# A change to a kernel

A Trainium2 kernel in raw Bass. Each change is traced through the code before it is run; then its result is given, and at the end why.

## The inputs

The reference program's inputs, by name, type and shape:

~~~text
x: float32 [50000, 128]
src: int32 [62500]
dst: int32 [62500]
L0_gnn_Wl: float32 [128, 128]
L0_gnn_bl: float32 [128]
L0_gnn_Wr: float32 [128, 128]
L0_gnn_br: float32 [128]
L1_gnn_W_msg: float32 [128, 128]
L1_gnn_b_msg: float32 [128]
L1_gnn_w_ih: float32 [384, 128]
L1_gnn_w_hh: float32 [384, 128]
L1_gnn_b_ih: float32 [384]
L1_gnn_b_hh: float32 [384]
L1_gnn_ln_gamma: float32 [128]
L1_gnn_ln_beta: float32 [128]
L2_gnn_w_self: float32 [128, 128]
L2_gnn_b_self: float32 [128]
L2_gnn_w_neigh: float32 [128, 128]
L2_gnn_b_neigh: float32 [128]
L3_gnn_W1: float32 [128, 128]
L3_gnn_b1: float32 [128]
L3_gnn_W2: float32 [128, 128]
L3_gnn_b2: float32 [128]
L3_gnn_W3: float32 [128, 128]
L3_gnn_b3: float32 [128]
~~~

## The kernel

This version passes the check below. Parts that the changes do not touch are left out, as marked.

~~~python
from contextlib import ExitStack
import concourse.bass as bass
from concourse import mybir
ALU = mybir.AluOpType
ACT = mybir.ActivationFunctionType
AX = mybir.AxisListType
F32 = mybir.dt.float32
F16 = mybir.dt.float16
BF16 = mybir.dt.bfloat16
I32 = mybir.dt.int32
P = 128
D = 128
N = 50000
E = 62500
A = 4
BLK = P * A
NB = -(-N // BLK)
LAST = N - BLK
SHIFT = ((NB - 1) * BLK - LAST) // A
COLS = NB * A
R = 6
S = 3
EP = 125
EJ = E // EP
C = 4
G2 = 2 * C
MAXT = -(-EJ // G2)
# ... lines 28 to 30 left out
ROWS = 396 * P
# ... lines 32 to 35 left out
L0, L1, L2, CV1, CV2, CV3 = range(6)
PHASES = 6
LN_EPS = 1e-5
NORM_EPS = {L0: 1e-6, CV1: 1e-8, CV2: 1e-8}
STAGES = {
    "own_added": (L0,),
    "prescaled": (L0, L2, CV1, CV2, CV3),
    "own_scaled": (CV3,),
    "own_ready": (L1, L2, CV1, CV3),
# ... lines 45 to 51 stand in the diff
    "norm_eps": (L0, CV1, CV2),
    "norm_inv": (L0, CV1, CV2),
    "residual": tuple(range(6)),
# ... lines 55 to 76 left out
    "kept": (L1,),
    "state": (L1,),
    "state_turned": (L1,),
# ... lines 80 to 92 stand in the diff
          w_self, b_self, w_neigh, b_neigh, W1, b1, W2, b2, W3, b3, out):
    with ExitStack() as ctx:
# ... lines 95 to 100 left out
        x1, x2, y3, h1, y4, y5 = (table(n, N) for n in ("x1", "x2", "y3", "h1", "y4", "y5"))
        sums = [table("sum_even", ROWS), table("sum_odd", ROWS)]
# ... lines 103 to 107 left out
        ones = sb("ones", [P, P])
        inv_n = sb("inv_n", [P, 2])
        powers = sb("powers", [P, 2, A])
        earlier = sb("earlier", [P, C, C * P])
        lane_f = sb("lane_f", [P, P], F16)
        col_f = sb("col_f", [P, COLS], F16)
        trash_f = sb("trash_f", [P, C])
        weights_T = sb("weights_T", [P, 9, D])
        straight = sb("straight", [P, 5, D])
        rows_bc = sb("rows_bc", [P, 10, D])
        bl_, br_, bmsg_, gamma_, beta_, bself_, bneigh_, bc1_, bc2_, bc3_ = range(10)
# ... lines 119 to 121 left out
        BIAS = {L0: bl_, L2: bself_, CV1: bc1_, CV2: bc2_, CV3: bc3_}
# ... lines 123 to 125 left out
        deg_d = sb("deg_d", [P, COLS])
        inv_s = sb("inv_s", [P, COLS])
        inv_d = sb("inv_d", [P, COLS])
        dis = sb("dis", [P, COLS])
        dis_inv = sb("dis_inv", [P, COLS])
        deg_gcn = sb("deg_gcn", [P, COLS])
        SCALE = {L0: inv_s, L2: inv_d, CV1: dis, CV2: dis, CV3: dis}
        SEED = {L0: own_n, L1: own_n, L2: own_n1, CV1: own_n1, CV2: own_n1}
        key_f = sb("key_f", [P, 2, KC])
        gidx = sb("gidx", [P, 2, KC], I32)
        trips = sb("trips", [1, 4], I32)
# ... lines 137 to 143 left out
        own, own_T, extra = ring(R), ring(R), ring(R)
        sm, scaled, gT = ring(S), ring(S), ring(S)
        u, r, res = ring(S), ring(S), ring(S)
        result, seed, update = ring(S), ring(S), ring(S)
        new, kept, state, cand = ring(S), ring(S), ring(S), ring(S)
# ... lines 149 to 171 left out
        key_now = sb("key_now", [P, 2, C])
        to_now = sb("to_now", [P, 2, C], I32)
        rows_in = sb("rows_in", [P, 2, C, D])
        rows_sum = sb("rows_sum", [P, 2, C, D])
        equal = sb("equal", [P, 2, C, C * P])
        junk = sb("junk", [P, C, C * P], BF16)
        pass_mark = sb("pass_mark", [P, 1])
        pass_mark_dve = sb("pass_mark_dve", [P, 1])
        n_earlier = sb("n_earlier", [P, 2, C])
        pick = sb("pick", [P, 2, 3, C])
# ... lines 182 to 185 left out
        bn6 = sb("bn6", [P, R, A, 6])
        mv = sb("mv", [P, R, A, 2])
        ve = sb("ve", [P, R, A])
        rs = sb("rs", [P, R, A])
        rsd = sb("rsd", [P, R, A])
        nb = sb("nb", [P, R, A])
        bn6_1 = sb("bn6_1", [P, R, A, 6])
        mv_1 = sb("mv_1", [P, R, A, 2])
        ve_1 = sb("ve_1", [P, R, A])
        rs_1 = sb("rs_1", [P, R, A])
        nb_1 = sb("nb_1", [P, R, A])
        junk_sq = sb("junk_sq", [P, S, A, D], BF16)
        bank = [ctx.enter_context(nc.psum_tensor(f"bank{i}", [P, BLK], F32)) for i in range(8)]
        stage = {n: sem(n) for n in STAGES}
        loaded = [sem(f"loaded{i}") for i in range(R)]
        stored = [sem(f"stored{i}") for i in range(R)]
# ... lines 202 to 208 left out
        staged, keys_turned, matched, counted, picked, to_ready, summed_eq, rows_out, added = (
# ... lines 210 to 212 left out
        class Blk:
# ... lines 214 to 217 left out
            def back(self, n):
                return Blk(self.b - n, self.slot - n, self.turn + (self.slot - n) // R)
            def exists(self):
                return not isinstance(self.b, int) or 0 <= self.b < NB
            def last(self):
                return isinstance(self.b, int) and self.b == NB - 1
        landed = [[sem(f"landed{ph}_{g}") for g in range(2)] for ph in range(PHASES)]
        def after(eng, name, ph, k):
            if k.exists():
                eng.wait_ge(stage[name], k.b + (base(name, ph) + 1))
        def after_stores(eng, ph, k):
            if k.exists():
                eng.wait_ge(stored[k.slot], (k.turn + 1) * (16 * STORES[ph]) + stores_before(ph, k.slot))
        def after_loads(eng, ph, k):
            eng.wait_ge(loaded[k.slot], (k.turn + 1) * 32 + 32 * ph * len(range(k.slot, NB, R)))
        def alone(eng):
            eng.sem_inc(s_alone, 1)
        def rows_of(t, k):
            first = LAST if k.last() else k.b * BLK
            return t[bass.ds(first, BLK), :].rearrange("(p a) d -> p (a d)", a=A)
        def col(t, k, a):
            return t[:, bass.ds(k.b * A + a, 1)]
        def cols(t, k):
            return t[:, bass.ds(k.b * A, A)].unsqueeze(2).to_broadcast([P, A, D])
        def each(i):
            return rows_bc[:, i, :].unsqueeze(1).to_broadcast([P, A, D])
        def sub(t, a):
            return t[:, a * D:(a + 1) * D]
        def v3(t):
            return t.rearrange("p (a d) -> p a d", a=A)
        def steps(eng, body, depth):
            first = -(-(depth + S) // R)
            whole = (NB - 2) // R
            for n in range(first * R):
                body(Blk(n, n, n // R))
            with eng.Fori(first, whole) as q:
                for slot in range(R):
                    body(Blk(q * R + slot, slot, q))
            for n in range(whole * R, NB + depth):
                body(Blk(n, n, n // R))
        block = ctx.enter_context(nc.Block())
        @block.sync
        def _(sp):
# ... lines 261 to 269 left out
            for i, v in enumerate((bl, br, b_msg, gamma, beta, b_self, b_neigh, b1, b2, b3)):
                sp.dma_start(rows_bc[:, i, :], v.rearrange("(o d) -> o d", o=1).to_broadcast([P, D])).then_inc(s_weights, 16)
            with nc.allow_non_contiguous_dma(reason="three numbers a partition, once"):
                sp.dma_start(gate_b[:, 0, :], b_ih.rearrange("(g p) -> p g", p=P)).then_inc(s_weights, 16)
                sp.dma_start(gate_b[:, 1, :], b_hh.rearrange("(g p) -> p g", p=P)).then_inc(s_weights, 16)
            sp.wait_ge(s_zero_tile, 1)
# ... lines 276 to 279 left out
            sp.wait_ge(s_hist_out, 1)
            for t, h in ((own_n, hist[0]), (deg_s, hist[1]), (deg_d, hist[2])):
                sp.dma_start(t[0:SHIFT, COLS - A:COLS], h[P - SHIFT:P, COLS - 2 * A:COLS - A]).then_inc(s_shift, 16)
                sp.dma_start(t[SHIFT:P, COLS - A:COLS], h[0:P - SHIFT, COLS - A:COLS]).then_inc(s_shift, 16)
            def load(ph, k):
                for name in {L0: ("residual",), L1: ("turned", "own_message"), L2: ("turned", "own_ready"),
                             CV1: ("own_ready",), CV2: ("residual",), CV3: ("own_ready",)}[ph]:
                    after(sp, name, ph, k.back(R))
                    alone(sp)
                sp.dma_start(own[:, k.slot, :], rows_of(OWN[ph], k)).then_inc(loaded[k.slot], 16)
# ... lines 290 to 316 stand in the diff
                sp.wait_ge(stored[slot], stores_before(PHASES, slot))
        @block.gpsimd
        def _(pool):
# ... lines 320 to 329 left out
            pool.iota(trash_k[:, :], [[0, KC // C], [P, C]], base=TRASH, channel_multiplier=1).then_inc(s_pool, 1)
# ... lines 331 to 346 left out
            last_turn = pool.value_load(trips[0:1, 1:2], min_val=1, max_val=MAXT - 1)
# ... lines 348 to 357 left out
            def add(ph, q, g, first=False):
                room = g % 2
# ... lines 360 to 366 left out
                for c in range(C):
                    pool.indirect_dma_start(sums[ph % 2], bass.IndirectOffsetOnAxis(ap=to_now[:, room, c:c + 1], axis=0),
                                            rows_sum[:, room, c, :], None, compute_op=ALU.add).then_inc(added[ph], 16)
            def aggregate(ph):
                if ph == L0:
                    pool.wait_ge(s_zeroed, 32)
                else:
                    for slot in range(R):
                        pool.wait_ge(stored[slot], stores_before(ph, slot))
# ... lines 376 to 384 left out
                pool.wait_ge(added[ph], turns * (32 * C))
                alone(pool)
                pool.memset(pass_mark[:, :], 0.0).then_inc(s_pass_done, 1)
# ... lines 388 to 434 stand in the diff
                    after(pool, "residual", L1, j.back(R))
                    pool.tensor_tensor(extra[:, j.slot, :], own[:, j.slot, :], scaled[:, j.s3, :],
                                       ALU.add).then_inc(stage["own_message"], 1)
                    after(pool, "own_message", L1, j)
                    pool.tensor_tensor(v3(extra[:, j.slot, :]), v3(extra[:, j.slot, :]), each(beta_),
                                       ALU.add).then_inc(stage["own_ready"], 1)
                j = k.back(4)
                if j.exists():
# ... lines 443 to 445 left out
                    after(pool, "state_turned", L1, j.back(S))
                    pool.tensor_tensor(kept[:, j.s3, :], own_T[:, j.slot, :], new[:, j.s3, :],
                                       ALU.subtract).then_inc(stage["old_less_new"], 1)
# ... lines 449 to 462 stand in the diff
        def _(pe):
            pe.wait_ge(s_const, 1)
# ... lines 465 to 479 left out
            def key_hist(c, slot, first=False):
                pe.wait_ge(s_key_hot, c + 1)
                for d in range(2):
                    last = nc.tensor.matmul(bank[1 + d][:, 0:COLS], hot_lane[:, 2 * slot + d, :], hot_col[:, 2 * slot + d, :],
                                            start=first, stop=True, skip_group_check=True)
# ... lines 485 to 517 stand in the diff
                after(pe, "turned_out", ph, k.back(2))
                for a in range(A):
                    if ph in (L0, L2):
                        nc.tensor.transpose(sub(bank[k.two], a), sub(own[:, k.slot, :], a), ident[:, :])
                    last = nc.tensor.transpose(sub(bank[2 + k.two], a), sub(scaled[:, k.s3, :], a), ident[:, :])
# ... lines 523 to 535 stand in the diff
            def column_sums(k):
                after(pe, "result", L0, k)
# ... lines 538 to 543 left out
            def dense(ph):
                def step(k):
                    if k.back(1).exists():
                        turn(ph, k.back(1))
                    if k.back(2).exists():
# ... lines 549 to 555 stand in the diff
                    after(pe, "turned_out", L1, k.back(1))
                    for a in range(A):
# ... lines 558 to 567 stand in the diff
                    last.then_inc(stage["state_turned"], 1)
                j = k.back(1)
                if j.exists():
# ... lines 571 to 575 left out
                    last.then_inc(stage["product"], 1)
# ... lines 577 to 590 left out
                    nc.tensor.matmul(bank[6][:, :], weights_T[:, 5, :], x_T, start=False, stop=True
                                     ).then_inc(stage["gates_zn"], 1)
# ... lines 593 to 599 stand in the diff
            for ph in range(PHASES):
                aggregate(ph)
                if ph == L1:
                    pe.wait_ge(s_mean, 1)
                    for g in range(3):
                        last = nc.tensor.matmul(bank[7][:, g:g + 1], weights_T[:, 1 + g, :], mean_col[:, :], start=True,
# ... lines 606 to 612 stand in the diff
        def _(act):
# ... lines 614 to 620 left out
            def group(ph, q, g, first=False):
                act.wait_ge(summed_eq[ph], q * 2 + (g + 1))
                if not first:
                    act.wait_ge(added[ph], q * (32 * C) + 16 * C * (g - 1))
                nc.scalar.copy(rows_sum[:, g, :, :].rearrange("p c d -> p (c d)"), bank[1 + g][:, :]).then_inc(rows_out[ph], 1)
# ... lines 626 to 631 left out
            def turned_out(ph, k):
                after(act, "turned", ph, k)
                if ph in (L0, L2):
                    after(act, "product", ph, k.back(R))
# ... lines 636 to 649 stand in the diff
                last.then_inc(stage["squared"], 1)
            def gelu(ph, k):
                after(act, "residual", ph, k)
                after(act, "result", ph, k.back(S))
                nc.scalar.activation(r[:, k.s3, :], res[:, k.s3, :], ACT.Gelu).then_inc(stage["gelued"], 1)
            def dense(ph):
                def step(k):
                    if k.back(1).exists():
                        turned_out(ph, k.back(1))
                    if ph in (CV1, CV2) and k.back(4).exists():
# ... lines 660 to 668 stand in the diff
                    after(act, "gates_zn", L1, k.back(R))
                    after(act, "old_less_new", L1, k.back(R))
# ... lines 671 to 679 stand in the diff
                if j.exists():
                    after(act, "candidate_in", L1, j)
# ... lines 682 to 687 stand in the diff
                    after(act, "reset_hidden", L1, j.back(S))
                    nc.scalar.activation(r[:, j.s3, :], bank[4][:, :], ACT.Sigmoid, bias=gate_c[:, 0:1]
                                         ).then_inc(stage["reset"], 1)
                    after(act, "gates_zn", L1, j)
# ... lines 692 to 697 stand in the diff
                    after(act, "gates_zn", L1, j.back(S))
                    nc.scalar.copy(u[:, j.s3, :], bank[3][:, :]).then_inc(stage["msg_out"], 1)
            for ph in range(PHASES):
                aggregate(ph)
# ... lines 702 to 708 stand in the diff
        def _(dve):
# ... lines 710 to 733 left out
            V.tensor_scalar(trips[:, 1:2], trips[:, 0:1], -1.0, None, ALU.add).then_inc(s_trips, 1)
# ... lines 735 to 744 left out
                last = V.tensor_tensor(pack[i][0:EP, :], pack[i][0:EP, :], place_f[0:EP, :], ALU.add)
# ... lines 746 to 751 stand in the diff
                last.then_inc(s_top, 1)
# ... lines 753 to 820 left out
            V.tensor_copy(deg_d[:, 0:on_grid], hist[2][:, 0:on_grid]).then_inc(s_hist_out, 1)
# ... lines 822 to 824 left out
            V.tensor_scalar(deg_gcn[:, :], deg_d[:, :], 1.0, None, ALU.add).then_inc(s_nodes, 1)
# ... lines 826 to 829 left out
            dve.wait_ge(s_weights, 16 * 22)
# ... lines 831 to 873 stand in the diff
                last.then_inc(stage["stats" + tag], 1)
                after(dve, "stats" + tag, ph, k)
                alone(dve)
                for a in range(A):
                    last = V.bn_aggr(mv[:, k.slot, a, :], bn6[:, k.slot, a, :])
                last.then_inc(stage["aggr" + tag], 1)
                after(dve, "aggr" + tag, ph, k)
                V.tensor_scalar(ve[:, k.slot, :], mv[:, k.slot, :, 1], LN_EPS, None, ALU.add).then_inc(stage["var_eps" + tag], 1)
            def shift(ph, k, mv, rs, nb, tag=""):
                V.scalar_tensor_tensor(out=nb[:, k.slot, :], in0=mv[:, k.slot, :, 0], scalar=-1.0, in1=rs,
                                       op0=ALU.mult, op1=ALU.mult).then_inc(stage["shifted" + tag], 1)
                after(dve, "shifted" + tag, ph, k)
            def residual(ph, k):
                x_ = own[:, k.slot, :] if ph in (L0, CV2) else extra[:, k.slot, :]
                if ph in NORM_EPS:
                    after(dve, "norm", ph, k)
                    V.tensor_scalar(nrm_e[:, k.slot, :], nrm[:, k.slot, :], NORM_EPS[ph], None, ALU.add).then_inc(stage["norm_eps"], 1)
# ... lines 891 to 897 stand in the diff
                        after_stores(dve, ph, k.back(S))
                    rows = r if ph == L0 else u
                    for a in range(A):
                        last = V.scalar_tensor_tensor(out=sub(res[:, k.s3, :], a), in0=sub(rows[:, k.s3, :], a),
                                                      scalar=nrm_inv[:, k.slot, a:a + 1], in1=sub(x_, a),
                                                      op0=ALU.mult, op1=ALU.add)
                else:
                    after(dve, "product", ph, k)
                    after(dve, "own_ready", ph, k)
                    last = V.tensor_tensor(res[:, k.s3, :], bank[4 + k.two][:, :], x_, ALU.add)
                last.then_inc(stage["residual"], 1)
                if ph in NORMED:
                    after(dve, "residual", ph, k)
                    statistics(ph, k, res[:, k.s3, :], bn6, mv, ve)
            def finish(ph, k):
                if ph in NORMED:
                    after(dve, "rstd", ph, k)
                    rs_ = rs[:, k.slot, :]
                    if ph == L2:
                        V.tensor_tensor(rsd[:, k.slot, :], rs_, dis[:, bass.ds(k.b * A, A)], ALU.mult).then_inc(stage["rstd_dis"], 1)
                        after(dve, "rstd_dis", ph, k)
                        rs_ = rsd[:, k.slot, :]
                    shift(ph, k, mv, rs_, nb)
                else:
                    after(dve, "gelued", ph, k)
                if ph in SEED:
                    after(dve, "seeded", ph, k.back(S))
                if ph == L0:
                    after(dve, "summed", ph, k.back(S))
                after_stores(dve, ph, k.back(S))
                for a in range(A):
                    if ph in NORMED:
                        last = V.tensor_scalar(sub(result[:, k.s3, :], a), sub(res[:, k.s3, :], a), rs_[:, a:a + 1],
                                               nb[:, k.slot, a:a + 1], ALU.mult, ALU.add)
                    else:
                        last = V.tensor_scalar(sub(result[:, k.s3, :], a), sub(r[:, k.s3, :], a), col(dis, k, a), None, ALU.mult)
                last.then_inc(stage["result"], 1)
            def dense(ph):
                def step(k):
                    if ph == L0 and k.exists():
                        after_loads(dve, ph, k)
                        for a in range(A):
                            last = V.scalar_tensor_tensor(out=sub(sm[:, k.s3, :], a), in0=sub(own[:, k.slot, :], a),
# ... lines 941 to 997 stand in the diff
                    after(dve, "candidate", L1, j.back(S))
                    V.scalar_tensor_tensor(out=cand[:, j.s3, :], in0=bank[5][:, :], scalar=gate_b[:, 1, 2:3],
                                           in1=r[:, j.s3, :], op0=ALU.add, op1=ALU.mult).then_inc(stage["reset_hidden"], 1)
# ... lines 1001 to 1006 stand in the diff
                    V.tensor_copy(mean_col[:, :], bank[6][:, 0:1]).then_inc(s_mean, 1)
                aggregate(ph)
                if ph == L1:
# ... lines 1010 to 1016 stand in the diff
        'L1_gnn_w_ih', 'L1_gnn_w_hh', 'L1_gnn_b_ih', 'L1_gnn_b_hh', 'L1_gnn_ln_gamma', 'L1_gnn_ln_beta',
# ... lines 1018 to 1034 left out
~~~

## The check

Each version is built for the chip and then run in the instruction-level simulator with its race detector on. The run must end, and the outputs must be finite and agree with the reference within bounds. A version can fail by a data race, a semaphore race, a deadlock, NaN or inf, wrong values, a read of memory that it has not written, or a refusal by the build. The simulator fills memory that was never written with NaN and refuses most reads of bytes that still belong to an earlier tile.

## Change 1, to the kernel above

~~~diff
--- before.py
+++ after.py
@@ -45,7 +45,7 @@
     "turned": tuple(range(6)),
     "turned_out": tuple(range(6)),
     "product": tuple(range(6)),
-    "biased": (L0, CV1, CV2),
+    "biased": (CV1, CV2),
     "relued": (L0,),
     "squared": (L0, CV1, CV2),
     "norm": (L0, CV1, CV2),
@@ -80,13 +80,15 @@
     "state_out": (L1,),
     "stats1": (L1,), "aggr1": (L1,), "var_eps1": (L1,),
     "rstd1": (L1,),
-    "shifted1": (L1,), "normed1": (L1,), "scaled1": (L1,),
+    "shifted1": (L1,), "scaled1": (L1,),
+    "normed1": (L1,),
 }
 def base(stage, ph):
     return NB * sum(q < ph for q in STAGES[stage])
 STORES = {L0: 2, L1: 2, L2: 2, CV1: 3, CV2: 2, CV3: 1}
 NORMED = (L0, L1, L2, CV3)
-FINAL = {ph: 8 if ph == L1 else 5 for ph in range(PHASES)}
+FINAL = {L0: 5, L1: 9, L2: 4, CV1: 5, CV2: 5, CV3: 4}
+DEPTH = 3
 def stores_before(ph, slot):
     return 16 * sum(STORES[q] for q in range(ph)) * len(range(slot, NB, R))
 def build(nc, x, src, dst, Wl, bl, Wr, br, W_msg, b_msg, w_ih, w_hh, b_ih, b_hh, gamma, beta,
@@ -290,27 +292,35 @@
                 after(sp, "turned" if ph == L1 else "prescaled", ph, k.back(S))
                 alone(sp)
                 sp.dma_start(sm[:, k.s3, :], rows_of(sums[ph % 2], k)).then_inc(loaded[k.slot], 16)
-            def store(ph, k):
+            def store_h1(k):
+                after(sp, "residual", CV1, k)
+                alone(sp)
+                sp.dma_start(rows_of(h1, k), res[:, k.s3, :]).then_inc(stored[k.slot], 16)
+            def store_result(ph, k):
                 if k.last():
                     after_stores(sp, ph, k.back(1))
+                    if ph == CV1:
+                        store_h1(k)
                 after(sp, "result", ph, k)
                 alone(sp)
                 sp.dma_start(rows_of(RESULT[ph], k), result[:, k.s3, :]).then_inc(stored[k.slot], 16)
-                if ph == CV1:
-                    sp.dma_start(rows_of(h1, k), res[:, k.s3, :]).then_inc(stored[k.slot], 16)
-                if ph in SEED:
-                    after(sp, "seeded", ph, k)
-                    alone(sp)
-                    sp.dma_start(rows_of(sums[(ph + 1) % 2], k), seed[:, k.s3, :]).then_inc(stored[k.slot], 16)
+            def store_seed(ph, k):
+                after(sp, "seeded", ph, k)
+                alone(sp)
+                sp.dma_start(rows_of(sums[(ph + 1) % 2], k), seed[:, k.s3, :]).then_inc(stored[k.slot], 16)
             def dense(ph):
                 sp.wait_ge(s_pass_done, ph + 1)
                 load(ph, Blk(0, 0, 0))
                 def step(k):
                     if not isinstance(k.b, int) or k.b + 1 < NB:
                         load(ph, k.back(-1))
-                    if k.back(FINAL[ph]).exists():
-                        store(ph, k.back(FINAL[ph]))
-                steps(sp, step, FINAL[ph] + 1)
+                    if ph in SEED and k.back(FINAL[ph] + 2).exists():
+                        store_seed(ph, k.back(FINAL[ph] + 2))
+                    if k.back(FINAL[ph] + 1).exists():
+                        store_result(ph, k.back(FINAL[ph] + 1))
+                    if ph == CV1 and k.back(FINAL[ph]).exists() and not k.back(FINAL[ph]).last():
+                        store_h1(k.back(FINAL[ph]))
+                steps(sp, step, FINAL[ph] + DEPTH)
             for ph in range(PHASES):
                 dense(ph)
             for slot in range(R):
@@ -388,47 +398,50 @@
             def power(ph, k, out_, in_, i, needs, gives):
                 after(pool, needs, ph, k)
                 pool.tensor_tensor(out_[:, k.slot, :], in_[:, k.slot, :], powers[:, i, :], ALU.pow).then_inc(stage[gives], 1)
-            def operands(ph, k):
+            def prescale(k):
+                after(pool, "own_added", L0, k)
+                after(pool, "turned", L0, k.back(S))
+                pool.tensor_tensor(v3(scaled[:, k.s3, :]), v3(sm[:, k.s3, :]), cols(SCALE[L0], k),
+                                   ALU.mult).then_inc(stage["prescaled"], 1)
+            def operand(ph, k):
                 after_loads(pool, ph, k)
-                if ph == L0:
-                    after(pool, "own_added", ph, k)
-                after(pool, "turned", ph, k.back(S))
-                pool.tensor_tensor(v3(scaled[:, k.s3, :]), v3(sm[:, k.s3, :]), cols(SCALE[ph], k),
-                                   ALU.mult).then_inc(stage["prescaled"], 1)
+                after(pool, "residual", ph, k.back(R))
                 if ph == L2:
-                    after(pool, "residual", ph, k.back(R))
                     pool.tensor_tensor(v3(extra[:, k.slot, :]), v3(own[:, k.slot, :]), each(BIAS[L2]),
                                        ALU.add).then_inc(stage["own_ready"], 1)
-                if ph in (CV1, CV3):
-                    after(pool, "residual", ph, k.back(R))
-                    last = pool.tensor_tensor(v3(extra[:, k.slot, :]), v3(own[:, k.slot, :]), cols(dis_inv, k), ALU.mult)
-                    if ph == CV1:
-                        last.then_inc(stage["own_ready"], 1)
-                    else:
-                        last.then_inc(stage["own_scaled"], 1)
-                        after(pool, "own_scaled", ph, k)
-                        pool.tensor_tensor(v3(extra[:, k.slot, :]), v3(extra[:, k.slot, :]), each(BIAS[CV3]),
-                                           ALU.add).then_inc(stage["own_ready"], 1)
+                    return
+                last = pool.tensor_tensor(v3(extra[:, k.slot, :]), v3(own[:, k.slot, :]), cols(dis_inv, k), ALU.mult)
+                if ph == CV1:
+                    last.then_inc(stage["own_ready"], 1)
+                else:
+                    last.then_inc(stage["own_scaled"], 1)
+                    after(pool, "own_scaled", ph, k)
+                    pool.tensor_tensor(v3(extra[:, k.slot, :]), v3(extra[:, k.slot, :]), each(BIAS[CV3]),
+                                       ALU.add).then_inc(stage["own_ready"], 1)
             def seeds(ph, k):
                 after(pool, "result", ph, k)
                 after_stores(pool, ph, k.back(S))
                 pool.tensor_tensor(v3(seed[:, k.s3, :]), v3(result[:, k.s3, :]), cols(SEED[ph], k),
                                    ALU.mult).then_inc(stage["seeded"], 1)
             def dense(ph):
+                last_power = 5 if ph == L0 else 4
                 def step(k):
+                    if ph in NORMED and k.back(last_power).exists():
+                        power(ph, k.back(last_power), rs, ve, 0, "var_eps", "rstd")
+                    if ph in SEED and k.back(FINAL[ph] + 1).exists():
+                        seeds(ph, k.back(FINAL[ph] + 1))
                     if k.exists():
-                        operands(ph, k)
-                    if ph in SEED and k.back(5).exists():
-                        seeds(ph, k.back(5))
+                        if ph == L0:
+                            prescale(k)
+                        if ph in (L2, CV1, CV3):
+                            operand(ph, k)
                     if ph in NORM_EPS and k.back(3).exists():
                         power(ph, k.back(3), nrm, ss, 1, "squared", "norm")
-                    if ph in NORMED and k.back(4).exists():
-                        power(ph, k.back(4), rs, ve, 0, "var_eps", "rstd")
-                steps(pool, step, FINAL[ph] + 1)
+                steps(pool, step, FINAL[ph] + DEPTH)
             def dense_gru(k):
-                if k.back(8).exists():
-                    seeds(L1, k.back(8))
-                j = k.back(2)
+                if k.back(7).exists():
+                    power(L1, k.back(7), rs_1, ve_1, 0, "var_eps1", "rstd1")
+                j = k.back(3)
                 if j.exists():
                     after_loads(pool, L1, j)
                     after(pool, "message", L1, j)
@@ -449,14 +462,12 @@
                     after(pool, "old_less_new", L1, j)
                     pool.tensor_tensor(kept[:, j.s3, :], kept[:, j.s3, :], update[:, j.s3, :],
                                        ALU.mult).then_inc(stage["kept"], 1)
-                if k.back(6).exists():
-                    power(L1, k.back(6), rs_1, ve_1, 0, "var_eps1", "rstd1")
-                if k.back(7).exists():
-                    power(L1, k.back(7), rs, ve, 0, "var_eps", "rstd")
+                if k.back(8).exists():
+                    power(L1, k.back(8), rs, ve, 0, "var_eps", "rstd")
             for ph in range(PHASES):
                 aggregate(ph)
                 if ph == L1:
-                    steps(pool, dense_gru, FINAL[ph] + 1)
+                    steps(pool, dense_gru, FINAL[ph] + DEPTH)
                 else:
                     dense(ph)
         @block.tensor
@@ -485,33 +496,40 @@
                 last.then_inc(s_key_hist, 1)
             pe.wait_ge(s_trips, 1)
             turns = pe.value_load(trips[0:1, 0:1], min_val=2, max_val=MAXT)
+            last_turn = pe.value_load(trips[0:1, 1:2], min_val=1, max_val=MAXT - 1)
             for c in range(G2):
                 key_hist(c, c % 2, first=c == 0)
             with pe.Fori(1, turns) as q:
                 for c in range(G2):
                     key_hist(q * G2 + c, c % 2)
-            def group(ph, q, g, first=False):
+            def keys(ph, q, g, first=False):
                 pe.wait_ge(staged[ph], q * 2 + (g + 1))
-                if not (first and g == 0):
+                if not first:
                     pe.wait_ge(matched[ph], q * 2 + g)
                 for c in range(C):
                     last = nc.tensor.transpose(sub(bank[0], c), key_now[:, g, c:c + 1].to_broadcast([P, P]), ident[:, :])
                 last.then_inc(keys_turned[ph], 1)
+            def sum_equal(ph, q, g, first=False):
+                room = g % 2
                 pe.wait_ge(matched[ph], q * 2 + (g + 1))
-                pe.wait_ge(landed[ph][g], q * (16 * C) + 16 * C)
+                pe.wait_ge(landed[ph][room], q * (16 * C) + (16 * C if g >= 0 else 0))
                 if not first:
                     pe.wait_ge(rows_out[ph], q * 2 + (g - 1))
                 for c in range(C):
                     for e in range(C):
-                        last = nc.tensor.matmul(sub(bank[1 + g], c), equal[:, g, e, c * P:(c + 1) * P], rows_in[:, g, e, :],
-                                                start=e == 0, stop=e == C - 1)
+                        last = nc.tensor.matmul(sub(bank[1 + room], c), equal[:, room, e, c * P:(c + 1) * P],
+                                                rows_in[:, room, e, :], start=e == 0, stop=e == C - 1)
                 last.then_inc(summed_eq[ph], 1)
             def aggregate(ph):
-                group(ph, 0, 0, first=True)
-                group(ph, 0, 1, first=True)
+                keys(ph, 0, 0, first=True)
+                keys(ph, 0, 1)
+                sum_equal(ph, 0, 0, first=True)
                 with pe.Fori(1, turns) as q:
-                    group(ph, q, 0)
-                    group(ph, q, 1)
+                    keys(ph, q, 0)
+                    sum_equal(ph, q, -1)
+                    keys(ph, q, 1)
+                    sum_equal(ph, q, 0)
+                sum_equal(ph, last_turn, 1)
             def turn(ph, k):
                 after_loads(pe, ph, k)
                 after(pe, "prescaled", ph, k)
@@ -523,13 +541,16 @@
                 last.then_inc(stage["turned"], 1)
             def multiply(ph, k):
                 after(pe, "turned_out", ph, k)
-                after(pe, "biased" if ph in NORM_EPS else "residual", ph, k.back(2))
+                after(pe, {L0: "relued", CV1: "biased", CV2: "biased"}.get(ph, "residual"), ph, k.back(2))
                 w_sum = {L0: straight[:, 1, :], L2: weights_T[:, 8, :], CV1: straight[:, 2, :], CV2: straight[:, 3, :],
                          CV3: straight[:, 4, :]}[ph]
                 w_own = {L0: straight[:, 0, :], L2: weights_T[:, 7, :]}.get(ph)
                 for a in range(A):
                     if w_own is not None:
-                        nc.tensor.matmul(sub(bank[4 + k.two], a), sub(own_T[:, k.slot, :], a), w_own, start=True, stop=False)
+                        if ph == L0:
+                            nc.tensor.matmul(sub(bank[4 + k.two], a), ones[0:1, :], rows_bc[0:1, bl_, :], start=True, stop=False)
+                        nc.tensor.matmul(sub(bank[4 + k.two], a), sub(own_T[:, k.slot, :], a), w_own, start=ph != L0,
+                                         stop=False)
                     last = nc.tensor.matmul(sub(bank[4 + k.two], a), sub(gT[:, k.s3, :], a), w_sum,
                                             start=w_own is None, stop=True)
                 last.then_inc(stage["product"], 1)
@@ -549,7 +570,7 @@
                         multiply(ph, k.back(2))
                     if ph == L0 and k.back(6).exists():
                         column_sums(k.back(6))
-                steps(pe, step, FINAL[ph] + 2)
+                steps(pe, step, FINAL[ph] + DEPTH)
             def dense_gru(k):
                 if k.exists():
                     after_loads(pe, L1, k)
@@ -558,10 +579,10 @@
                         nc.tensor.transpose(sub(bank[0], a), sub(own[:, k.slot, :], a), ident[:, :])
                         last = nc.tensor.transpose(sub(bank[1], a), sub(sm[:, k.s3, :], a), ident[:, :])
                     last.then_inc(stage["turned"], 1)
-                j = k.back(5)
+                j = k.back(6)
                 if j.exists():
                     after(pe, "state", L1, j)
-                    ahead = j.back(-2)
+                    ahead = j.back(-3)
                     after(pe, "msg_out", L1, ahead if ahead.exists() else Blk(NB - 1, NB - 1, (NB - 1) // R))
                     for a in range(A):
                         last = nc.tensor.transpose(sub(bank[3], a), sub(kept[:, j.s3, :], a), ident[:, :])
@@ -593,7 +614,7 @@
                 j = k.back(2)
                 if j.exists():
                     after(pe, "message", L1, j)
-                    after(pe, "state_out", L1, j.back(3))
+                    after(pe, "state_out", L1, j.back(4))
                     for a in range(A):
                         last = nc.tensor.transpose(sub(bank[3], a), sub(scaled[:, j.s3, :], a), ident[:, :])
                     last.then_inc(stage["msg_turned"], 1)
@@ -606,7 +627,7 @@
                                                 stop=True, skip_group_check=True)
                     last.then_inc(s_gate_mm, 1)
                     pe.wait_ge(s_gate_c, 1)
-                    steps(pe, dense_gru, FINAL[ph] + 1)
+                    steps(pe, dense_gru, FINAL[ph] + DEPTH)
                 else:
                     dense(ph)
         @block.scalar
@@ -636,14 +657,23 @@
                     nc.scalar.copy(own_T[:, k.slot, :], bank[k.two][:, :])
                 after(act, "product", ph, k.back(S))
                 nc.scalar.copy(gT[:, k.s3, :], bank[2 + k.two][:, :]).then_inc(stage["turned_out"], 1)
+            def prescale(ph, k):
+                after_loads(act, ph, k)
+                after(act, "turned", ph, k.back(S))
+                for a in range(A):
+                    last = nc.scalar.activation(sub(scaled[:, k.s3, :], a), sub(sm[:, k.s3, :], a), ACT.Copy,
+                                                scale=col(SCALE[ph], k, a))
+                last.then_inc(stage["prescaled"], 1)
             def squares(ph, k):
-                after(act, "biased", ph, k)
                 rows = u
                 if ph == L0:
+                    after(act, "product", ph, k)
                     after(act, "residual", ph, k.back(S))
-                    nc.scalar.activation(r[:, k.s3, :], u[:, k.s3, :], ACT.Relu).then_inc(stage["relued"], 1)
+                    nc.scalar.activation(r[:, k.s3, :], bank[4 + k.two][:, :], ACT.Relu).then_inc(stage["relued"], 1)
                     after(act, "relued", ph, k)
                     rows = r
+                else:
+                    after(act, "biased", ph, k)
                 for a in range(A):
                     last = nc.scalar.activation(junk_sq[:, k.s3, a, :], sub(rows[:, k.s3, :], a), ACT.Square,
                                                 accum_out=ss[:, k.slot, a:a + 1])
@@ -660,9 +690,11 @@
                         gelu(ph, k.back(4))
                     if ph in NORM_EPS and k.back(3).exists():
                         squares(ph, k.back(3))
+                    if ph in (L2, CV3) and k.exists():
+                        prescale(ph, k)
                 if ph in (CV1, CV2):
                     nc.scalar.preload_act_table(ACT.Gelu)
-                steps(act, step, FINAL[ph] + 1)
+                steps(act, step, FINAL[ph] + DEPTH)
             def dense_gru(k):
                 if k.exists():
                     after(act, "turned", L1, k)
@@ -671,9 +703,10 @@
                     nc.scalar.copy(own_T[:, k.slot, :], bank[0][:, :])
                     after(act, "product", L1, k.back(S))
                     nc.scalar.copy(gT[:, k.s3, :], bank[1][:, :]).then_inc(stage["turned_out"], 1)
-                j = k.back(5)
+                j = k.back(6)
                 if j.exists():
                     after(act, "state_turned", L1, j)
+                    after(act, "var_eps1", L1, j.back(S))
                     after(act, "normed1", L1, j.back(S))
                     nc.scalar.copy(state[:, j.s3, :], bank[3][:, :]).then_inc(stage["state_out"], 1)
                 j = k.back(4)
@@ -682,6 +715,15 @@
                     after(act, "state", L1, j.back(S))
                     nc.scalar.activation(new[:, j.s3, :], cand[:, j.s3, :], ACT.Tanh, bias=gate_c[:, 2:3]
                                          ).then_inc(stage["candidate"], 1)
+                j = k.back(7)
+                if j.exists():
+                    after(act, "shifted1", L1, j)
+                    after(act, "state_out", L1, j)
+                    after(act, "result", L1, j.back(S))
+                    for a in range(A):
+                        last = nc.scalar.activation(sub(res[:, j.s3, :], a), sub(state[:, j.s3, :], a), ACT.Identity,
+                                                    bias=nb_1[:, j.slot, a:a + 1], scale=rs_1[:, j.slot, a:a + 1])
+                    last.then_inc(stage["normed1"], 1)
                 j = k.back(3)
                 if j.exists():
                     after(act, "gates_rh", L1, j)
@@ -692,6 +734,14 @@
                     after(act, "kept", L1, j.back(S))
                     nc.scalar.activation(update[:, j.s3, :], bank[6][:, :], ACT.Sigmoid, bias=gate_c[:, 1:2]
                                          ).then_inc(stage["update"], 1)
+                j = k.back(FINAL[L1] + 1)
+                if j.exists():
+                    after(act, "result", L1, j)
+                    after_stores(act, L1, j.back(S))
+                    for a in range(A):
+                        last = nc.scalar.activation(sub(seed[:, j.s3, :], a), sub(result[:, j.s3, :], a), ACT.Copy,
+                                                    scale=col(SEED[L1], j, a))
+                    last.then_inc(stage["seeded"], 1)
                 j = k.back(2)
                 if j.exists():
                     after(act, "msg_turned", L1, j)
@@ -702,7 +752,7 @@
                 if ph == L1:
                     act.wait_ge(s_gate_c, 1)
                     nc.scalar.preload_act_table(ACT.Sigmoid)
-                    steps(act, dense_gru, FINAL[ph] + 1)
+                    steps(act, dense_gru, FINAL[ph] + DEPTH)
                 else:
                     dense(ph)
         @block.vector
@@ -746,6 +796,7 @@
             link(last)
             dve.wait_ge(s_trips, 1)
             turns = dve.value_load(trips[0:1, 0:1], min_val=2, max_val=MAXT)
+            last_turn = dve.value_load(trips[0:1, 1:2], min_val=1, max_val=MAXT - 1)
             with dve.Fori(0, turns) as q:
                 for i in range(2):
                     last = V.max(top8[:, i, :], pack[i])
@@ -831,43 +882,49 @@
             V.tensor_tensor(rows_bc[:, bl_, :], rows_bc[:, bl_, :], rows_bc[:, br_, :], ALU.add)
             link(V.tensor_tensor(rows_bc[:, bself_, :], rows_bc[:, bself_, :], rows_bc[:, bneigh_, :], ALU.add))
             V.memset(pass_mark_dve[:, :], 0.0).then_inc(s_biases, 1)
-            def group(ph, q, g, first=False):
+            def stage_in(ph, q, g, first=False):
                 key = 0 if ph == L0 else 1
                 at_ = bass.ds(q * G2 + g * C, C)
                 if not first:
                     dve.wait_ge(landed[ph][g], q * (16 * C))
                 V.tensor_copy(idx_now[:, g, :], gidx[:, key, at_])
                 V.tensor_copy(key_now[:, g, :], key_f[:, key, at_]).then_inc(staged[ph], 1)
+            def match(ph, q, g, first=False):
+                room = g % 2
                 dve.wait_ge(keys_turned[ph], q * 2 + (g + 1))
                 if not first:
                     dve.wait_ge(summed_eq[ph], q * 2 + (g - 1))
                 for c in range(C):
-                    last = V.tensor_scalar(equal[:, g, c, :], bank[0][:, :], key_now[:, g, c:c + 1], None, ALU.is_equal)
+                    last = V.tensor_scalar(equal[:, room, c, :], bank[0][:, :], key_now[:, room, c:c + 1], None, ALU.is_equal)
                 last.then_inc(matched[ph], 1)
                 dve.wait_ge(matched[ph], q * 2 + (g + 1))
                 for c in range(C):
                     n = (c + 1) * P
-                    last = V.scalar_tensor_tensor(out=junk[:, c, 0:n], in0=equal[:, g, c, 0:n], scalar=1.0,
+                    last = V.scalar_tensor_tensor(out=junk[:, c, 0:n], in0=equal[:, room, c, 0:n], scalar=1.0,
                                                   in1=earlier[:, c, 0:n], op0=ALU.mult, op1=ALU.mult,
-                                                  accum_out=n_earlier[:, g, c:c + 1])
+                                                  accum_out=n_earlier[:, room, c:c + 1])
                 last.then_inc(counted[ph], 1)
-                V.tensor_tensor(pick[:, g, 0, :], trash_f[:, :], key_now[:, g, :], ALU.subtract)
+                V.tensor_tensor(pick[:, room, 0, :], trash_f[:, :], key_now[:, room, :], ALU.subtract)
                 dve.wait_ge(counted[ph], q * 2 + (g + 1))
-                V.tensor_scalar(pick[:, g, 1, :], n_earlier[:, g, :], 1.0, None, ALU.min).then_inc(picked[ph], 1)
+                V.tensor_scalar(pick[:, room, 1, :], n_earlier[:, room, :], 1.0, None, ALU.min).then_inc(picked[ph], 1)
                 dve.wait_ge(picked[ph], q * 6 + (3 * g + 1))
-                V.tensor_tensor(pick[:, g, 2, :], pick[:, g, 0, :], pick[:, g, 1, :], ALU.mult).then_inc(picked[ph], 1)
+                V.tensor_tensor(pick[:, room, 2, :], pick[:, room, 0, :], pick[:, room, 1, :], ALU.mult).then_inc(picked[ph], 1)
                 dve.wait_ge(picked[ph], q * 6 + (3 * g + 2))
-                V.tensor_tensor(pick[:, g, 0, :], pick[:, g, 2, :], key_now[:, g, :], ALU.add).then_inc(picked[ph], 1)
+                V.tensor_tensor(pick[:, room, 0, :], pick[:, room, 2, :], key_now[:, room, :], ALU.add).then_inc(picked[ph], 1)
                 dve.wait_ge(picked[ph], q * 6 + (3 * g + 3))
                 if not first:
                     dve.wait_ge(added[ph], q * (32 * C) + 16 * C * (g - 1))
-                V.tensor_copy(to_now[:, g, :], pick[:, g, 0, :]).then_inc(to_ready[ph], 1)
+                V.tensor_copy(to_now[:, room, :], pick[:, room, 0, :]).then_inc(to_ready[ph], 1)
             def aggregate(ph):
-                group(ph, 0, 0, first=True)
-                group(ph, 0, 1, first=True)
+                stage_in(ph, 0, 0, first=True)
+                stage_in(ph, 0, 1, first=True)
+                match(ph, 0, 0, first=True)
                 with dve.Fori(1, turns) as q:
-                    group(ph, q, 0)
-                    group(ph, q, 1)
+                    stage_in(ph, q, 0)
+                    match(ph, q, -1)
+                    stage_in(ph, q, 1)
+                    match(ph, q, 0)
+                match(ph, last_turn, 1)
             def statistics(ph, k, rows, bn6, mv, ve, tag=""):
                 for a in range(A):
                     last = V.bn_stats(bn6[:, k.slot, a, :], sub(rows, a))
@@ -891,7 +948,9 @@
                     after(dve, "norm_eps", ph, k)
                     V.reciprocal(nrm_inv[:, k.slot, :], nrm_e[:, k.slot, :]).then_inc(stage["norm_inv"], 1)
                     after(dve, "norm_inv", ph, k)
-                    if ph != L0:
+                    if ph == L0:
+                        after(dve, "squared", ph, k)
+                    else:
                         after(dve, "gelued", ph, k.back(S))
                     if ph == CV1:
                         after(dve, "own_ready", ph, k)
@@ -941,57 +1000,29 @@
                                                           scalar=col(own_n, k, a), in1=sub(sm[:, k.s3, :], a),
                                                           op0=ALU.mult, op1=ALU.add)
                         last.then_inc(stage["own_added"], 1)
-                    if k.back(5).exists():
-                        finish(ph, k.back(5))
-                    if k.back(4).exists():
-                        residual(ph, k.back(4))
-                    j = k.back(2)
-                    if ph in NORM_EPS and j.exists():
+                    j = k.back(FINAL[ph] - 1)
+                    if j.exists():
+                        residual(ph, j)
+                    j = k.back(3)
+                    if ph in (CV1, CV2) and j.exists():
                         after(dve, "product", ph, j)
-                        after(dve, "relued" if ph == L0 else "squared", ph, j.back(S))
+                        after(dve, "squared", ph, j.back(S))
                         V.tensor_tensor(v3(u[:, j.s3, :]), v3(bank[4 + j.two][:, :]), each(BIAS[ph]),
                                         ALU.add).then_inc(stage["biased"], 1)
+                    if ph in (CV1, CV2) and k.exists():
+                        after_loads(dve, ph, k)
+                        after(dve, "turned", ph, k.back(S))
+                        for a in range(A):
+                            last = V.tensor_scalar(sub(scaled[:, k.s3, :], a), sub(sm[:, k.s3, :], a), col(dis, k, a), None,
+                                                   ALU.mult)
+                        last.then_inc(stage["prescaled"], 1)
+                    if k.back(FINAL[ph]).exists():
+                        finish(ph, k.back(FINAL[ph]))
                 if ph == L2:
                     dve.wait_ge(s_roots, 1)
-                steps(dve, step, FINAL[ph] + 1)
+                steps(dve, step, FINAL[ph] + DEPTH)
             def dense_gru(k):
-                j = k.back(8)
-                if j.exists():
-                    finish(L1, j)
-                j = k.back(7)
-                if j.exists():
-                    after(dve, "rstd1", L1, j)
-                    shift(L1, j, mv_1, rs_1[:, j.slot, :], nb_1, "1")
-                    for a in range(A):
-                        last = V.tensor_scalar(sub(res[:, j.s3, :], a), sub(state[:, j.s3, :], a), rs_1[:, j.slot, a:a + 1],
-                                               nb_1[:, j.slot, a:a + 1], ALU.mult, ALU.add)
-                    last.then_inc(stage["normed1"], 1)
-                    after(dve, "normed1", L1, j)
-                    V.tensor_tensor(v3(res[:, j.s3, :]), v3(res[:, j.s3, :]), each(gamma_), ALU.mult).then_inc(stage["scaled1"], 1)
-                    after(dve, "scaled1", L1, j)
-                    after(dve, "own_ready", L1, j)
-                    V.tensor_tensor(res[:, j.s3, :], res[:, j.s3, :], extra[:, j.slot, :], ALU.add).then_inc(stage["residual"], 1)
-                    after(dve, "residual", L1, j)
-                    statistics(L1, j, res[:, j.s3, :], bn6, mv, ve)
-                j = k.back(6)
-                if j.exists():
-                    after(dve, "state_out", L1, j)
-                    statistics(L1, j, state[:, j.s3, :], bn6_1, mv_1, ve_1, "1")
-                j = k.back(5)
-                if j.exists():
-                    after(dve, "kept", L1, j)
-                    after(dve, "candidate", L1, j)
-                    V.tensor_tensor(kept[:, j.s3, :], kept[:, j.s3, :], new[:, j.s3, :], ALU.add).then_inc(stage["state"], 1)
-                j = k.back(1)
-                if j.exists():
-                    after(dve, "product", L1, j)
-                    after(dve, "own_message", L1, j.back(S))
-                    after(dve, "msg_turned", L1, j.back(S))
-                    for a in range(A):
-                        last = V.scalar_tensor_tensor(out=sub(scaled[:, j.s3, :], a), in0=rows_bc[:, bmsg_, :],
-                                                      scalar=col(deg_d, j, a), in1=sub(bank[2], a), op0=ALU.mult, op1=ALU.add)
-                    last.then_inc(stage["message"], 1)
-                j = k.back(3)
+                j = k.back(4)
                 if j.exists():
                     after(dve, "gates_rh", L1, j)
                     after(dve, "reset", L1, j)
@@ -1001,6 +1032,39 @@
                     after(dve, "gates_zn", L1, j)
                     after(dve, "reset_hidden", L1, j)
                     V.tensor_tensor(cand[:, j.s3, :], cand[:, j.s3, :], bank[7][:, :], ALU.add).then_inc(stage["candidate_in"], 1)
+                j = k.back(7)
+                if j.exists():
+                    after(dve, "rstd1", L1, j)
+                    shift(L1, j, mv_1, rs_1[:, j.slot, :], nb_1, "1")
+                j = k.back(8)
+                if j.exists():
+                    after(dve, "normed1", L1, j)
+                    V.tensor_tensor(v3(res[:, j.s3, :]), v3(res[:, j.s3, :]), each(gamma_), ALU.mult).then_inc(stage["scaled1"], 1)
+                    after(dve, "scaled1", L1, j)
+                    after(dve, "own_ready", L1, j)
+                    V.tensor_tensor(res[:, j.s3, :], res[:, j.s3, :], extra[:, j.slot, :], ALU.add).then_inc(stage["residual"], 1)
+                    after(dve, "residual", L1, j)
+                    statistics(L1, j, res[:, j.s3, :], bn6, mv, ve)
+                j = k.back(1)
+                if j.exists():
+                    after(dve, "product", L1, j)
+                    after(dve, "own_message", L1, j.back(S))
+                    after(dve, "msg_turned", L1, j.back(S))
+                    for a in range(A):
+                        last = V.scalar_tensor_tensor(out=sub(scaled[:, j.s3, :], a), in0=rows_bc[:, bmsg_, :],
+                                                      scalar=col(deg_d, j, a), in1=sub(bank[2], a), op0=ALU.mult, op1=ALU.add)
+                    last.then_inc(stage["message"], 1)
+                if k.back(9).exists():
+                    finish(L1, k.back(9))
+                j = k.back(5)
+                if j.exists():
+                    after(dve, "kept", L1, j)
+                    after(dve, "candidate", L1, j)
+                    V.tensor_tensor(kept[:, j.s3, :], kept[:, j.s3, :], new[:, j.s3, :], ALU.add).then_inc(stage["state"], 1)
+                j = k.back(6)
+                if j.exists():
+                    after(dve, "state_out", L1, j)
+                    statistics(L1, j, state[:, j.s3, :], bn6_1, mv_1, ve_1, "1")
             for ph in range(PHASES):
                 if ph == L1:
                     dve.wait_ge(stage["summed"], NB)
@@ -1010,7 +1074,7 @@
                     dve.wait_ge(s_gate_mm, 1)
                     link(V.tensor_tensor(gate_c[:, :], bank[7][:, 0:3], gate_b[:, 0, :], ALU.add))
                     V.tensor_tensor(gate_c[:, 0:2], gate_c[:, 0:2], gate_b[:, 1, 0:2], ALU.add).then_inc(s_gate_c, 1)
-                    steps(dve, dense_gru, FINAL[ph] + 1)
+                    steps(dve, dense_gru, FINAL[ph] + DEPTH)
                 else:
                     dense(ph)
 _INS = ['x', 'src', 'dst', 'L0_gnn_Wl', 'L0_gnn_bl', 'L0_gnn_Wr', 'L0_gnn_br', 'L1_gnn_W_msg', 'L1_gnn_b_msg',
~~~

### Trace

**Step 1. The hunks in order.**
- STAGES: `biased` loses L0. FINAL becomes 5/9/4/5/5/4. DEPTH is 3.
- SP: `store` splits into `store_h1`, `store_result` and `store_seed`, on `stored[slot]`.
- Pool: `prescale` is for L0 only, `operand` for L2, CV1 and CV3. L1 seeds leave Pool. Powers move, and `own_message` work goes to k-3.
- PE aggregation: `keys` and `sum_equal` are one group apart (bank0, bank1/2), with a `last_turn` register.
- PE L0: the bias enters by a K=1 matmul into bank4/5, released by `relued`.
- PE L1: `state_turned` moves from k-5 to k-6, `ahead` becomes j+3, and the msg transposes wait for `state_out` of j-4 (bank3).
- ACT: prescale for L2 and CV3, ReLU from PSUM, `state_out` at k-6, `normed1` at k-7, L1 seeds at k-10.
- DVE: `stage_in` and `match` split, CV1/CV2 prescale, and the dense and GRU bodies are reordered.

**Step 2. Loop range.** NB = 98. For L1 the depth is 12, so `first` = ceil(15/6) = 3 and `whole` = 16. Blocks 0..17 are static, 18..95 are looped, and 96..109 are static. The deepest backward reference is 10+3 = 13, and 18-13 = 5 is a real block. The last L1 seed store is at step 97+11 = 108, inside 109.

**Step 3. Does split aggregation deadlock?** DVE runs stage(0,0), stage(0,1), match(0,0). PE runs keys(0,0), keys(0,1) with `matched` ≥ 1, then sum(0,0). At q=1, stage_in(1,0) needs landed[0] ≥ 64. match(1,-1) needs keys_turned ≥ 2, summed_eq ≥ 0 and picked ≥ 4, 5, 6. keys(1,0) needs staged ≥ 3 and matched ≥ 2. sum(1,-1) needs landed[1] ≥ 64 and rows_out ≥ 0. keys(1,1) needs staged ≥ 4 and matched ≥ 3, and match(1,0) needs summed_eq ≥ 1 and added ≥ 64. Each is supplied by an earlier item. `key_now[0]` is overwritten only after match(0,0), whose `keys_turned` wait covers the PE read. The tail match(last_turn,1) needs keys_turned ≥ 2·last+2, which is the total. Pool's gather lines are left out; the printed counts are consistent.

**Step 4. L0 bias matmul.** The K=1 matmul has start=True on sub a, and the next two accumulate on it. A start clears the bank's bits, not data, as the Trainium skill's PSUM page says, and earlier subs are complete by then. `rows_bc[bl_]` is written by DVE before `own_added`, and PE reaches it through own_added, prescaled, turned and turned_out. Bank4/5 reuse waits for `relued` of k-2, the only reader. DVE's read of `r` follows `norm_inv`, which follows `squared`, itself after `relued`. Closed.

**Step 5. Stores.** CV1 puts h1 at k-5, result at k-6, seed at k-7. residual(k) at step k+4 needs all 48 of block k-3, whose seed store is SP step k+4, following seeded(k-3) at Pool step k+3. Those do not depend on residual(k). For block 97, store_seed(96) comes earlier in the same SP step, so `after_stores` of block 96 can be met. Its h1 is then issued once, since the other call excludes `last()`.

**Step 6. CV1/CV2 and the new prescales.** DVE and ACT prescale wait for loads and for `turned` of k-3. SP load of `sm` waits for `prescaled` of k-3. L2 and CV3 `multiply` wait for `residual` of k-2, done at DVE step k+1 for that k. These close. ACT.Copy with a [P,1] scale is an ACTIVATE operand form that the skill describes; whether the builder takes it is not printed.

**Step 7. L1 bank3, steady state.** Bank3 holds alternately msg and state transposes. At PE step k: state_turned(k-6) waits for msg_out(k-3), then msg(k-2) waits for state_out((k-2)-4) = state_out(k-6). Step k=50: state_turned(44) after msg_out(47), then msg(48) after state_out(44). Step 51: state_turned(45) waits for msg_out(48), so state_out(44) is covered through msg(48). Closed while msg exists.

**Step 8. L1 bank3, tail.** The last msg is block 97 at PE step 99, waiting for state_out(93). Afterwards `j = k.back(2)` does not exist and that wait vanishes. What then orders ACT's read of bank3, `state_out(j-1)`, before PE's `state_turned(j)`? PE's own waits there are `state` of j and `msg_out` of 97, the latter long met.

In the old DVE body, statistics(k-6), which waits for state_out(k-6), stood before state(k-5). So state(j) implied state_out(j-1), which closed the tail. The new body puts `state` of k-5 first and `after(dve, "state_out", L1, j)` for k-6 last. Now state(j) implies only state_out(j-2) by that route.

**Step 9. Could another chain close it?** Take j=96. PE step 102 writes bank3 after state(96), and needs state_out(95).
- state(96) is DVE step 101. Before it come candidate_in(97), shift(94), normed1(93), finish(92), and statistics(94) from step 100. The newest `state_out` reached is 94.
- state(96) waits for candidate(96), which is ACT step 100. There state_out(94) precedes it; state_out(95) is ACT step 101.
- kept(96) is Pool step 100; its printed waits are old_less_new(96) and state_turned(93). Nothing of block 95's `state_out` feeds them.
- DVE's candidate_in(97) uses reset(97), ACT step 100, and gates_zn(97). The gate matmuls belong to block 97 and can have no need of ACT step 101; their lines are partly left out, but gates_zn(97) is needed by update(97) in ACT step 100, so it cannot depend on step 101.
- PE steps 101 and 102 hold no product or msg work.

So PE can start transposes of kept(96) into bank3 while ACT's `nc.scalar.copy(state[:, j.s3, :], bank[3][:, :])` for block 95 is not ordered with it. j=97 has the same gap: candidate(97) is ACT step 101, state_out(96) is ACT step 102. Both accesses cover all of bank3, so this is a read/write race and a possible bank collision.

**Step 10. Other L1 places.** `state` reuse waits for var_eps1 and normed1 of j-3. `res` in ACT waits for result(j-3). `extra` at k-3 waits for residual(k-9). The L1 seed waits for stores(j-3). No cycle appears: normed1(k-7) follows shifted1 in the DVE part before DVE waits on normed1(k-8).

**Step 11. Weighing.** No printed fault comes before the L1 tail, and no deadlock was found. The unordered bank3 pair at blocks 95/96 and 96/97 is in the dependence graph on every schedule, so the race detector should report it in the L1 dense phase. The forecast is a data race on PSUM bank3.

Verdict before the run: it fails with a data race (chance of passing: 9 in 100).

### Result

The version failed with a data race.

~~~text
PsumBankConflict: PSUM bank conflict (core 0): PE WRITE(bank3) and the earlier Activation READ(bank3) both use PSUM bank 3, partitions 0-31, and nothing orders them: the earlier instruction is Activation instruction #2164 and engine PE is only synchronized with Activation instructions through #2163.
Prior Instruction I-10557 : ACT TensorCopy wait:S[normed1]>=92 out=[dt.float32@arena_set+26624:[[29184, 128], [1, 512]]] in=[dt.float32@bank3_set:[[512, 128], [1, 512]]]  update:S[state_out]++1
Current Instruction I-7328 :  PE Matmult wait:S[msg_out]>=98 out=[dt.float32@bank3_set:[[512, 128], [1, 128]]] in=[dt.float32@ident_set:[[128, 128], [1, 128]], dt.float32@arena_set+25600:[[29184, 128], [1, 128]]] start_tensor_calc=True stop_tensor_calc=True is_transpose=True tile_size=(128, 128) tile_position=(0, 0) 
~~~

## Trying a fix

Steps 8 and 9 found this fault. `normed1` ≥ 92 marks ACT's `state_out` copy of block 94; `msg_out` ≥ 98 fits PE's `state_turned` of block 95, one block before step 9's pair. PE needs `state_out` of j-1 at this write, which also covers blocks 96 and 97.

~~~diff
--- before.py
+++ after.py
@@ -583,4 +583,5 @@
                 if j.exists():
                     after(pe, "state", L1, j)
+                    after(pe, "state_out", L1, j.back(1))
                     ahead = j.back(-3)
                     after(pe, "msg_out", L1, ahead if ahead.exists() else Blk(NB - 1, NB - 1, (NB - 1) // R))
~~~

PE now waits for the copy that last read bank3 before each state transpose. In steady state `msg_out` of j+3 already follows `state_out` of j-1 on ACT, so no cycle appears; in the tail that copy needs only `state_turned` of j-1 and older norm stages. The next `state_out` increment follows this wait. L2 and the CV phases have not been reached by the failing run, so a hidden fault there is the main risk. Chance of passing: 84 in 100.

The patched version passed the check.

The run confirms that with the added wait each bank3 read is ordered before the next state transpose, and that the later phases pass too; the patched version was not run on a chip. This is a cure: the wait is redundant while msg blocks remain, and in the tail it gives up only the overlap that was the fault. Putting `statistics` back ahead of `state` on DVE would likely also serve, at the cost of part of the new order.

## Why change 1 failed

The Trainium skill's PSUM page gives the rule: two engines' accesses to one bank and quadrant need an order. Before the change, the last msg transpose waited for `state_out` of 94, and `statistics` ahead of `state` on DVE carried each later read of the tail to PE. On a chip, an overlap of that TensorE write with the ScalarE read would raise an error and mostly corrupt the read; the timing there is not run.

The trace in hindsight. Steps 8 and 9 decided it. Steps 9 and 11 name the pairs 95/96 and 96/97, which are unordered, but the list is one short: 94/95 comes before them and is the one reported. At PE step 101, `state` of 95, `candidate` of 95 (ACT step 99) and `msg_out` of 97 reach only `state_out` of 93. The other two pairs follow by the same argument, not reported. The failing run stopped in L1, so its message says nothing of the later phases in steps 5 and 6; the patched version, one line apart, was built and ran through them, which also settles the doubt in step 6 about the builder. Step 3 rested partly on left-out Pool lines, step 9 partly on left-out gate lines.

To carry over. When pipeline stages sharing a PSUM bank are shifted or reordered, check the drain steps after one user's blocks run out: list which wait on the surviving user still covers the previous block's read, including waits inherited through another engine's program order.
